# A change to a kernel

A Trainium2 kernel in raw Bass. Each change is traced through the code before it is run; then its result is given, and at the end why.

## The inputs

From the reference program:

~~~python
kernel_name = 'mk_flamingo_gated_d4_seqx_r8_42c45b'
~~~

The reference program's inputs, by name, type and shape:

~~~text
x: float32 [32, 128, 128]
ctx_1024: float32 [32, 128, 128]
mask_Bx1x1xS2_ik0: int32 [32, 1, 1, 128]
mask_1x1xSxS2_ff0: float32 [1, 1, 128, 128]
g_xattn: float32 [4]
g_ffn: float32 [4]
L0_xattn_Wq: float32 [128, 128]
L0_xattn_bq: float32 [128]
L0_xattn_Wk: float32 [128, 128]
L0_xattn_bk: float32 [128]
L0_xattn_Wv: float32 [128, 128]
L0_xattn_bv: float32 [128]
L0_xattn_Wo: float32 [128, 128]
L0_xattn_bo: float32 [128]
L0_ffn_router_w: float32 [8, 128]
L0_ffn_router_b: float32 [8]
L0_ffn_expert_weights: float32 [8, 128, 128]
L1_xattn_w_q: float32 [1024, 128]
L1_xattn_w_k: float32 [1024, 128]
L1_xattn_w_v: float32 [1024, 128]
L1_xattn_w_o: float32 [128, 1024]
L1_ffn_Wr: float32 [128, 8]
L1_ffn_W1: float32 [8, 128, 512]
L1_ffn_b1: float32 [8, 512]
L1_ffn_W2: float32 [8, 512, 128]
L1_ffn_b2: float32 [8, 128]
L2_xattn_Wq: float32 [128, 128]
L2_xattn_bq: float32 [128]
L2_xattn_Wk: float32 [128, 128]
L2_xattn_bk: float32 [128]
L2_xattn_Wv: float32 [128, 128]
L2_xattn_bv: float32 [128]
L2_xattn_Wo: float32 [128, 128]
L2_xattn_bo: float32 [128]
L2_ffn_rW1: float32 [128, 256]
L2_ffn_rb1: float32 [256]
L2_ffn_rW2: float32 [256, 4]
L2_ffn_rb2: float32 [4]
L2_ffn_We1: float32 [4, 128, 512]
L2_ffn_be1: float32 [4, 512]
L2_ffn_We2: float32 [4, 512, 128]
L2_ffn_be2: float32 [4, 128]
L3_xattn_Wq: float32 [128, 128]
L3_xattn_bq: float32 [128]
L3_xattn_Wk: float32 [128, 128]
L3_xattn_bk: float32 [128]
L3_xattn_Wv: float32 [8, 8]
L3_xattn_bv: float32 [8]
L3_xattn_Wo: float32 [128, 8]
L3_xattn_bo: float32 [128]
L3_ffn_w1: float32 [512, 128]
L3_ffn_conv_w: float32 [512, 1, 3]
L3_ffn_conv_b: float32 [512]
L3_ffn_w2: float32 [128, 512]
~~~

## The kernel

This version passes the check below. Parts that the changes do not touch are left out, as marked.

~~~python
import numpy as np
import concourse.bass as bass
from concourse import mybir
from contextlib import ExitStack
F32 = mybir.dt.float32
BF16 = mybir.dt.bfloat16
I32 = mybir.dt.int32
ALU = mybir.AluOpType
ACT = mybir.ActivationFunctionType
X_AXIS = mybir.AxisListType.X
NB, S, D = 32, 128, 128
NP = NB // 2
P = 128
H = 16
DK = D // H
DKW = 64
QUADS = H // 4
LN_EPS = 1e-5
NEG = -1.0e9
NEVER = -1.0e30
def wait(eng, sem, value):
    if isinstance(value, int) and value <= 0:
        return
    eng.wait_ge(sem, value)
# ... lines 25 to 54 left out
class Chain:
    def __init__(self, eng, sem):
        self.eng, self.sem, self.count = eng, sem, 0
    def __call__(self, ins):
        self.count += 1
        ins.then_inc(self.sem, 1)
        self.eng.wait_ge(self.sem, self.count)
def cols(t, b, n):
    return t[:, bass.ds(b * n, n)]
def keep_clock(nc, st, bank, n):
    for _ in range(n):
        nc.tensor.matmul(bank, st.identb[:, :], st.own_rows[:, 0:4, :].rearrange("p b k -> p (b k)"), start=True, stop=True)
class Loads:
    def __init__(self, nc, name):
        self.sem, self.total = nc.alloc_semaphore(f"loaded_{name}"), 0
    def __call__(self, eng, to, source):
        eng.dma_start(to, source).then_inc(self.sem, 16)
        self.total += 16
def weight_tiles(nc, st, sb):
    st.small = {}
# ... lines 75 to 77 left out
        st.small[layer] = dict(w_q=tile("w_q", [P, D]), w_k=tile("w_k", [P, D]), w_v=tile("w_v", [P, D]),
                               w_o=tile("w_o", [P, D]),
                               b_q=tile("b_q", [P, 1]), b_k=tile("b_k", [P, 1]), b_v=tile("b_v", [P, D]),
                               b_o=tile("b_o", [P, D]))
    shared = sb("early_weights_or_value_parts", [P, 3 * GB * QUADS * (4 * 32 + DK)])
    st.v_parts = shared[:, :].bitcast(BF16).rearrange("p (s u k) -> p s u k", s=3, k=4 * 32 + DK)
    st.wide = {n: shared[:, i * H * DKW:(i + 1) * H * DKW] for i, n in enumerate(("w_q", "w_k", "w_v", "w_o"))}
    st.linear = dict(w_e=shared[:, 4 * H * DKW:4 * H * DKW + 8 * D].rearrange("p (e d) -> p e d", d=D), w_r=sb("w_r_f0", [P, 8]),
                     b_r=sb("b_r_f0", [P, 8]))
    st.wide["w_o"] = st.wide["w_o"].rearrange("p (c n) -> p c n", n=D)
    st.capacity = dict(w_r=sb("w_r_f1", [P, 8]), b1=sb("b1_f1", [P, 8, 4]), b2=sb("b2_f1", [P, 8]))
    st.gelu = dict(r_w1=sb("r_w1_f2", [P, 2 * D]), r_w2=sb("r_w2_f2", [P, 2, 4]), r_b1=sb("r_b1_f2", [P, 2]),
                   r_b2=sb("r_b2_f2", [P, 4]), w1=sb("w1_f2", [P, 4, 512]), w2=sb("w2_f2", [P, 4, 4, D]),
                   b1=sb("b1_f2", [P, 16]), b2=sb("b2_f2", [P, 4 * D]))
    spare = sb("conv_weights_or_copies", [P, 8 * 512])
    st.early_spare = shared[:, 0:8 * 512].bitcast(BF16).rearrange("p (n k c) -> p n k c", n=2, k=8)
    st.conv_spare = spare[:, :].bitcast(BF16).rearrange("p (n k c) -> p n k c", n=2, k=8)
    st.conv = dict(w1=spare[:, 0:512], w2=spare[:, 512:1024], taps=spare[:, 1024:2560].rearrange("p (k h) -> p k h", k=3),
                   conv_b=sb("conv_b_f3", [P, 512]), w_tap=spare[:, 2560:4096].rearrange("p (k h) -> p k h", k=3),
                   w2_int=sb("w2_int_f3", [P, 4, D], BF16),
                   bias3=sb("bias3_f3", [P, 512], BF16), out_scale=sb("out_scale_f3", [P, 1]))
    st.loads = {n: Loads(nc, n) for n in ("attn0", "linear", "wide", "capacity", "attn2", "gelu", "attn3", "conv")}
def load_small(st, arg, eng, layer):
# ... lines 101 to 106 left out
    if layer == 3:
        for h in range(H):
            own = slice(h * DK, (h + 1) * DK)
# ... lines 110 to 150 left out
    load(eng, t["taps"][:, :, :].rearrange("p k h -> p (k h)"),
         arg["L3_ffn_conv_w"].rearrange("k h -> (k h)").partition_broadcast(P))
    load(eng, t["conv_b"][:, :], arg["L3_ffn_conv_b"].partition_broadcast(P))
def setup(nc, st, arg):
    with ExitStack() as ctx:
# ... lines 156 to 162 stand in the diff
        def _(sp):
            for c in range(4):
                sp.dma_start(st.x[:, c * chunk * D:(c + 1) * chunk * D].rearrange("p (b d) -> p b d", d=D),
                             arg["x"][c * chunk:(c + 1) * chunk].rearrange("b p d -> p b d")).then_inc(x_in[c], 16)
            sp.wait_ge(w_zero, 1)
            load_small(st, arg, sp, 0)
            load_linear(st, arg, sp)
        @block.gpsimd
        def _(pool):
            nc.gpsimd.memset(st.small[3]["w_v"][:, :], 0.0).then_inc(w_zero, 1)
            nc.gpsimd.memset(st.ident[:, :], 0.0)
# ... lines 174 to 181 stand in the diff
            nc.gpsimd.memset(st.ones_pad[:, 3 * DK:4 * DK], 1.0)
            nc.gpsimd.affine_select(out=st.ident[:, :], in_=st.ident[:, :], compare_op=ALU.not_equal, fill=1.0,
                                    base=0, pattern=[[-1, P]], channel_multiplier=1)
            nc.gpsimd.affine_select(out=st.tri[:, :], in_=st.tri[:, :], compare_op=ALU.is_gt, fill=0.0,
# ... lines 186 to 207 stand in the diff
            act.dma_start(st.gates[:, 4:8], arg["g_ffn"].partition_broadcast(P)).then_inc(g_in, 16)
            act.wait_ge(g_in, 32)
            nc.scalar.activation(st.tanh_g[:, :], st.gates[:, :], ACT.Tanh)
        @block.vector
        def _(dve):
            dve.wait_ge(consts, 1)
            nc.vector.tensor_copy(st.identb[:, :], st.ident[:, :])
# ... lines 215 to 218 left out
            nc.vector.tensor_reduce(st.ident32[:, :], st.ident[:, :].rearrange("p (g t) -> p t g", t=32), axis=X_AXIS, op=ALU.add)
def norm_scalars(nc, st, ctx, tag):
    chain, var_ready, std_ready, rstd_ready = (nc.alloc_semaphore(f"{n}_{tag}")
                                               for n in ("ln_chain", "ln_var", "ln_std", "ln_rstd"))
    s6 = st.stats[:, :].rearrange("p (b s) -> p b s", s=6)
    def on_vector(dve):
        link = Chain(dve, chain)
        t, var = st.ln_tmp, st.ln_var
        link(nc.vector.tensor_tensor(t[:, :], s6[:, :, 1], s6[:, :, 4], ALU.add))
# ... lines 228 to 230 left out
        link(nc.vector.tensor_tensor(var[:, :], s6[:, :, 2], s6[:, :, 5], ALU.add))
        link(nc.vector.tensor_scalar(var[:, :], var[:, :], 1.0 / D, LN_EPS, ALU.mult, ALU.add))
        nc.vector.scalar_tensor_tensor(out=var[:, :], in0=t[:, :], scalar=0.25, in1=var[:, :],
                                       op0=ALU.mult, op1=ALU.add).then_inc(var_ready, 1)
# ... lines 235 to 255 left out
def heads_apart(v_pad, r, odd):
    return v_pad[:, r, :].rearrange("p (u k) -> p u k", u=QUADS)[:, :, 0:128] \
        .rearrange("p u (j c) -> p u j c", c=32)[:, :, :, odd:2 * DK:2]
def attention_small(nc, st, arg, layer, mask=None, select=False):
    GW = GB * S
    KV0, TQ0 = (3, NG) if select else (EARLY, 2)
    with ExitStack() as ctx:
        def sb(n, shape, dt=F32):
            return ctx.enter_context(nc.sbuf_tensor(f"{n}_{layer}", shape, dt))
        def ps(n, width, dt=F32):
            return ctx.enter_context(nc.psum_tensor(f"{n}_{layer}", [P, width], dt))
        def sem(n):
            return nc.alloc_semaphore(f"{n}_{layer}")
        w_q, w_k, w_v, w_o, b_q, b_k, b_v, b_o = (st.small[layer][n] for n in "w_q w_k w_v w_o b_q b_k b_v b_o".split())
        loaded, n_loaded = st.loads[f"attn{layer}"].sem, st.loads[f"attn{layer}"].total
# ... lines 271 to 276 left out
        q_rep, k_rep = ([sb(f"{n}{i}", [P, 8, GW], BF16) for i in range(RING - 1)] + [spare[:, i, :, :]]
                        for i, n in enumerate(("q_rep", "k_rep")))
        v_pad, spread, ones_pad, ones_b, own_rows = st.v_pad, st.spread, st.ones_pad, st.ones_b, st.own_rows
        neg_max, rest = sb("neg_max", [P, 2, H]), sb("rest", [P, H])
# ... lines 281 to 298 left out
        scores = [ps("scores0", 8 * S), ps("scores1", 8 * S)]
# ... lines 300 to 302 left out
        lower, upper = slice(0, GW), slice(GW, 2 * GW)
        def kv_bank(c):
            if c >= KV0:
                return scores[1][:, upper], scores[0][:, upper]
# ... lines 307 to 310 left out
        ctx_in = [sem(f"ctx_in{i}") for i in range(CR)]
        k_copied, q_copied = ([sem(f"{n}{i}") for i in range(RING)] for n in ("k_copied", "q_copied"))
# ... lines 313 to 316 left out
        s = {n: sem(n) for n in names}
        moved, moved_last = [sem(f"moved{i}") for i in range(DENSE)], [sem(f"moved_last{u}") for u in range(2)]
        s_done, max_done = (s["s0_done"], s["s1_done"]), (s["max0_done"], s["max1_done"])
# ... lines 320 to 325 left out
        scale = 1.0 / np.sqrt(float(DK))
# ... lines 327 to 362 left out
        def gather_heads(eng, i, batches=(0, 1), halves=(0, 1)):
# ... lines 364 to 366 left out
            for half in halves:
                rows = slice(64 * half, 64 * half + 64)
# ... lines 369 to 424 left out
        def _(pool):
# ... lines 426 to 428 left out
            def add_bias(c):
# ... lines 430 to 432 left out
                p.tensor_tensor(xg, xg, b_o[:, :].unsqueeze(1).to_broadcast([P, GB, D]), ALU.add).then_inc(s["bias_added"], 1)
# ... lines 434 to 439 left out
            def values_apart(b):
                pool.wait_ge(s["v_ready"], b // GB + 1)
                wait(pool, s["sums_done"], b - 1)
                p.tensor_tensor(heads_apart(v_pad, b % 2, 0), cols(v_all, b % (VR * GB), D).rearrange("p (g j e) -> p g j e", g=QUADS, e=DK),
                                b_v[:, :].rearrange("p (g j e) -> p g j e", g=QUADS, e=DK), ALU.add).then_inc(s["vpad_ready"], 1)
            def split_max(b):
# ... lines 446 to 451 left out
                p.tensor_copy(high, neg).then_inc(s["split"], 1)
                pool.wait_ge(s["split"], 3 * b + 1)
                p.tensor_tensor(left, neg, high, ALU.subtract).then_inc(s["split"], 1)
                pool.wait_ge(s["split"], 3 * b + 2)
                p.tensor_copy(mid, left).then_inc(s["split"], 1)
                pool.wait_ge(s["split"], 3 * b + 3)
# ... lines 458 to 488 left out
        def _(pe):
# ... lines 490 to 506 left out
            fill = {"t": turn_queries, "q": queries, "k": keys, "v": values}
# ... lines 508 to 543 left out
            def score_heads(to, still, moving, b, pair, stop):
                at = slice(b % GB * S, b % GB * S + S)
                still, moving = still[b // GB % RING], moving[b // GB % RING]
                for j in range(4):
                    for half in range(2):
                        rows = slice(64 * half, 64 * half + 64)
# ... lines 550 to 553 left out
            def direct(b, pair):
# ... lines 555 to 569 left out
                wait(pe, max_done[pair], b)
# ... lines 571 to 606 left out
            def turn_shift(b):
# ... lines 608 to 610 left out
                wait(pe, s["x_done"], b - 2 if select else b - LATE - 1)
# ... lines 612 to 615 left out
            def contexts_and_sums(b, half):
# ... lines 617 to 619 left out
                if half == 0:
                    pe.wait_ge(s["vpad_ready"], b + 1)
                    wait(pe, s["both_done"], b - 1)
                    wait(pe, s["x_done"], b - LATE)
# ... lines 624 to 632 left out
            def contexts(b):
# ... lines 634 to 638 left out
                wait(pe, s["x_done"], b - 1)
                first = b % (2 * GB) * QUADS
                padded = [v_parts[:, part, first:first + QUADS, :].rearrange("p g k -> p (g k)") for part in range(3)]
                for g in range(QUADS):
                    for k, table in enumerate(padded):
                        for j in range(4):
                            nc.tensor.matmul(heads[b % 2][32 * j:32 * j + 32, 0:S],
# ... lines 646 to 648 left out
                                             skip_group_check=True)
            def sums(b):
# ... lines 651 to 658 left out
                nc.tensor.matmul(heads[b % 2][:, S:2 * S], own_rows[:, b % 8, :], dropped[:, b // 8, :],
                                 start=False, stop=True, skip_group_check=True).then_inc(s["sums_done"], 1)
# ... lines 661 to 701 left out
        def _(act):
            ln_scalar(act)
            if mask == "keys":
                rows = arg["key_mask"].rearrange("(b k) -> b k", k=S)
                for g in range(QUADS):
                    act.dma_start(key_int[quad_rows(g), :], rows).then_inc(s["mask_in"], 16)
# ... lines 708 to 711 left out
            def copy_turned(c):
                act.wait_ge(s["xt_done"], c + 1)
                wait(act, s["q_done"], c - 1)
                nc.scalar.activation(xn_t[:, c % 2, :], tq_bank(c)[0], ACT.Copy).then_inc(s["xnt_done"], 1)
# ... lines 716 to 728 left out
            def copy_values(c):
                act.wait_ge(s["v_done"], c + 1)
                wait(act, s["vpad_ready"], GB * (c - VR + 1))
                nc.scalar.activation(value_group(c), kv_bank(c)[1], ACT.Copy).then_inc(s["v_ready"], 1)
            def high_of(name, u, whole, parts):
# ... lines 734 to 736 left out
                nc.scalar.activation(parts[:, u % 2, 0, :], unit(whole, u), ACT.Copy).then_inc(s[name + "_high"], 1)
            def mid_of(name, u, whole, parts):
                act.wait_ge(s[name + "_rest"], u + 1)
                nc.scalar.activation(parts[:, u % 2, 1, :], unit(whole, u), ACT.Copy).then_inc(s[name + "_mid"], 1)
            def high_values(c):
                act.wait_ge(s["v_ready"], c + 1)
                wait(act, s["sums_done"], GB * (c - 1))
                nc.scalar.activation(part_of(c, 0), values_of(c), ACT.Copy).then_inc(s["high_done"], 1)
            def mid_values(c):
                act.wait_ge(s["rest_done"], c + 1)
                nc.scalar.activation(part_of(c, 1), values_of(c), ACT.Copy).then_inc(s["mid_done"], 1)
# ... lines 748 to 797 left out
            def exponents(b, pair):
# ... lines 799 to 803 left out
                nc.scalar.activation(probs[:, b % 2, pair, :], turned[:, :], ACT.Exp, **bias).then_inc(s["exp_done"], 1)
            def copy_shift(b):
# ... lines 806 to 809 left out
                nc.scalar.activation(shift[:, b % 2, :], shift_ps[b % 2], ACT.Copy).then_inc(s["shift_ready"], 1)
            def copy_heads(b):
# ... lines 812 to 817 left out
                nc.scalar.activation(both[:, i % DENSE, :, b % 2, :], heads[b % 2][:, 0:2 * S].rearrange("p (h k) -> p h k", h=2), ACT.Copy).then_inc(s["both_done"], 1)
# ... lines 819 to 842 left out
        def _(dve):
# ... lines 844 to 858 left out
            def add_values(c):
# ... lines 860 to 862 left out
                v.tensor_tensor(value_group(c).rearrange("p (u d) -> p u d", d=D), kv_bank(c)[1].rearrange("p (u d) -> p u d", d=D),
                                b_v[:, :].unsqueeze(1).to_broadcast([P, GB, D]), ALU.add).then_inc(s["v_ready"], 1)
# ... lines 865 to 872 left out
            v.tensor_scalar(scaled_bq[:, :], b_q[:, :], scale, None, ALU.mult).then_inc(s["bq_ready"], 1)
# ... lines 874 to 914 left out
            def maximum(b, pair):
# ... lines 916 to 919 left out
                v.tensor_reduce(neg_max[:, b % 2, 8 * pair:8 * pair + 8], scores[pair][:, :].rearrange("p (h k) -> p h k", k=S),
                                axis=X_AXIS, op=ALU.max, negate=True).then_inc(max_done[pair], 1)
# ... lines 922 to 938 left out
            def add_result(b):
# ... lines 940 to 944 left out
                v.scalar_tensor_tensor(out=xb, in0=result_of(b), scalar=gate, in1=xb, op0=ALU.mult,
                                       op1=ALU.add).then_inc(s["x_done"], 1)
            def statistics(b):
                if not real(b):
                    return
                dve.wait_ge(s["x_done"], b + 1)
# ... lines 951 to 979 left out
class Feed:
    def __init__(self, nc, st, ctx, tag, banks):
        self.nc, self.st, self.banks = nc, st, banks
        self.xn = ctx.enter_context(nc.sbuf_tensor(f"xn_{tag}", [P, 2, 2 * D], F32))
        self.xn_t = ctx.enter_context(nc.sbuf_tensor(f"xn_t_{tag}", [P, 2, 2 * S], F32))
        self.xn_done, self.xt_done, self.xnt_done = (
            nc.alloc_semaphore(f"{n}_{tag}") for n in ("xn_done", "xt_done", "xnt_done"))
    def vector(self, dve, p, r, base):
        wait(dve, self.xt_done, p + (base - 1))
        self.normalise(p, r).then_inc(self.xn_done, 1)
    def normalise(self, p, r):
        st = self.st
# ... lines 992 to 996 left out
    def tensor(self, pe, p, r, base):
        pe.wait_ge(self.xn_done, p + (base + 1))
        wait(pe, self.xnt_done, p + (base - 1))
# ... lines 1000 to 1003 left out
    def scalar(self, act, p, r, base, out=None):
        act.wait_ge(self.xt_done, p + (base + 1))
        self.nc.scalar.activation(self.xn_t[:, r, :] if out is None else out, self.banks[r][:, 0:2 * S], ACT.Copy) \
            .then_inc(self.xnt_done, 1)
class Router:
    def __init__(self, nc, ctx, tag, n_experts):
        self.nc, self.e, self.tag = nc, n_experts, tag
        def sb(n, width):
            return ctx.enter_context(nc.sbuf_tensor(f"{n}_{tag}", [P, width], F32))
# ... lines 1013 to 1025 left out
    def scalar(self, act):
        act.wait_ge(self.shifted, 1)
        self.nc.scalar.activation(self.left[:, :], self.prob[:, :], ACT.Exp).then_inc(self.exp_done, 1)
# ... lines 1029 to 1058 left out
def linear_experts(nc, st, arg):
    E, EPS = 8, 1e-10
    with ExitStack() as ctx:
        def sb(n, shape, dt=F32):
            return ctx.enter_context(nc.sbuf_tensor(f"{n}_f0", shape, dt))
        def ps(n):
            return ctx.enter_context(nc.psum_tensor(f"{n}_f0", [P, 512], F32))
        def sem(n):
            return nc.alloc_semaphore(f"{n}_f0")
# ... lines 1068 to 1074 left out
        const, logit_done, direct_done, scaled_done, z_done, x_done, weights_done, chain = (
            sem(n) for n in "const logit_done direct_done scaled_done z_done x_done weights_done chain".split())
        summed = [sem("summed0"), sem("summed1")]
        folded = [sem("folded0"), sem("folded1")]
# ... lines 1079 to 1089 left out
        def _(pool):
            router.pool(pool).then_inc(const, 1)
            def fold(p, r, half):
# ... lines 1093 to 1100 left out
                for u in range(2):
# ... lines 1102 to 1105 left out
                    last.then_inc(x_done, 1)
            pairs(pool, fold, NP)
        @block.tensor
        def _(pe):
            pe.wait_ge(st.loads["linear"].sem, st.loads["linear"].total)
# ... lines 1111 to 1141 left out
        def _(act):
# ... lines 1143 to 1146 left out
            def weigh(p, r, half):
                for u in range(2):
                    act.wait_ge(scaled_done, p * 2 + (u + 1))
                    wait(act, x_done, p * 2 + (u - 3))
                    for e in range(4):
                        last = nc.scalar.activation(z[:, r, u, e * D:(e + 1) * D], scaled[r][u][:, e * D:(e + 1) * D], ACT.Copy,
                                                    scale=weight_of(p, u, 4 + e))
# ... lines 1154 to 1156 left out
        def _(dve):
# ... lines 1158 to 1161 left out
            dve.wait_ge(st.loads["linear"].sem, st.loads["linear"].total)
# ... lines 1163 to 1180 left out
            def add_experts(p, r, half):
                for e in range(4):
                    for u in range(2):
# ... lines 1184 to 1188 left out
                        v.scalar_tensor_tensor(out=xb, in0=direct[r][u][:, e * D:(e + 1) * D], scalar=weight_of(p, u, e),
                                               in1=xb, op0=ALU.mult, op1=ALU.add).then_inc(summed[u], 1)
                if not (isinstance(p, int) and p == 0):
                    statistics(p - 1)
            def statistics(p):
                dve.wait_ge(x_done, p * 2 + 2)
# ... lines 1195 to 1198 left out
def capacity_experts(nc, st, arg):
# ... lines 1200 to 1203 left out
    with ExitStack() as ctx:
        def sb(n, shape, dt=F32):
            return ctx.enter_context(nc.sbuf_tensor(f"{n}_f1", shape, dt))
        def ps(n):
            return ctx.enter_context(nc.psum_tensor(f"{n}_f1", [P, 512], F32))
        def sem(n):
            return nc.alloc_semaphore(f"{n}_f1")
# ... lines 1211 to 1222 left out
        (const, logit_done, sel_done, xs_done, xs_copied, h_done, h_copied, y_done, y_copied, yb_done,
         row_done, row_copied, selg_done, out_done, x_scaled, chain, count_done) = (
            sem(n) for n in "const logit_done sel_done xs_done xs_copied h_done h_copied y_done y_copied "
            "yb_done row_done row_copied selg_done out_done x_scaled chain count_done".split())
        w_sem = [sem(f"w_ring{i}") for i in range(WR)]
# ... lines 1228 to 1253 left out
        def _(pe):
            pe.wait_ge(st.loads["capacity"].sem, st.loads["capacity"].total)
# ... lines 1256 to 1300 left out
            def rows(p, r):
                pe.wait_ge(yb_done, p + 1)
                pe.wait_ge(selg_done, p + 1)
                wait(pe, row_copied, 2 * p - 2)
                for u in range(2):
                    out = bank[2 * r + u]
                    for k in range(2):
                        part = slice((2 * u + k) * EC // 2, (2 * u + k + 1) * EC // 2)
                        nc.tensor.transpose(out[0:EC // 2, k * P:(k + 1) * P], y_pair[:, r, part], st.ident[:, :])
                        last = nc.tensor.transpose(out[0:EC // 2, (2 + k) * P:(3 + k) * P], select_g[:, r, part], st.ident[:, :])
                last.then_inc(row_done, 1)
# ... lines 1312 to 1324 left out
        def _(act):
# ... lines 1326 to 1337 left out
            act.wait_ge(st.loads["capacity"].sem, st.loads["capacity"].total)
# ... lines 1339 to 1347 left out
            def row_copy(p, r, half):
                act.wait_ge(row_done, p + 1)
                wait(act, out_done, p - 1)
                for u in range(2):
                    nc.scalar.activation(y_rows[:, r, u, :, :].rearrange("p a d -> p (a d)"), bank[2 * r + u][0:EC // 2, 0:2 * P],
                                         ACT.Copy)
                    nc.scalar.activation(scatter[:, r, u, :, :].rearrange("p a d -> p (a d)"),
                                         bank[2 * r + u][0:EC // 2, 2 * P:4 * P], ACT.Copy).then_inc(row_copied, 1)
            pairs(act, row_copy, NP)
        @block.vector
        def _(dve):
# ... lines 1359 to 1363 left out
            dve.wait_ge(st.loads["capacity"].sem, st.loads["capacity"].total)
# ... lines 1365 to 1385 left out
            for e in range(E):
                for h in range(2):
                    dve.wait_ge(y_done, 2 * e + h + 1)
                    v.tensor_scalar(y_slots[:, h * NB // 2:(h + 1) * NB // 2, e, :],
                                    bank[4 + h][:, 0:HALF].rearrange("p (b c) -> p b c", c=CAP), b2[:, e:e + 1], None,
                                    ALU.add).then_inc(y_copied, 1)
            def gated_selection(p, r):
# ... lines 1393 to 1395 left out
                v.tensor_tensor(select_g[:, r, :].rearrange("p (e c) -> p e c", c=CAP),
                                select[:, r, :].rearrange("p (e c) -> p e c", c=CAP),
                                cols(gate, p, 2 * E).unsqueeze(2).to_broadcast([P, 2 * E, CAP]), ALU.mult).then_inc(selg_done, 1)
            def residual(p, r):
                dve.wait_ge(out_done, p + 1)
                xp = cols(st.x, p, 2 * D)
                v.tensor_tensor(xp, bank[4 + r][:, 0:2 * D], xp, ALU.add).then_inc(x_scaled, 1)
# ... lines 1403 to 1407 left out
def conv_weights(nc, st, ctx, tot):
    HID = 512
    def sb(n, shape, dt=F32):
        return ctx.enter_context(nc.sbuf_tensor(f"{n}_cw", shape, dt))
    w1, w2, taps, conv_b, w_tap, w2_int, bias3, out_scale = (
        st.conv[n] for n in "w1 w2 taps conv_b w_tap w2_int bias3 out_scale".split())
# ... lines 1414 to 1419 left out
    def vector(dve, link):
        v = nc.vector
        dve.wait_ge(st.loads["conv"].sem, st.loads["conv"].total)
# ... lines 1423 to 1445 left out
def gelu_experts(nc, st, arg):
    E, HID, BLK = 4, 512, 4
    HC, NBLK, BT = HID // P, NB // 4, 4 * S
    with ExitStack() as ctx:
        def sb(n, shape, dt=F32):
            return ctx.enter_context(nc.sbuf_tensor(f"{n}_f2", shape, dt))
        def ps(n):
            return ctx.enter_context(nc.psum_tensor(f"{n}_f2", [P, 512], F32))
        def sem(n):
            return nc.alloc_semaphore(f"{n}_f2")
        r_w1, r_w2, r_b1, r_b2, w1, w2, b1, b2 = (st.gelu[n] for n in "r_w1 r_w2 r_b1 r_b2 w1 w2 b1 b2".split())
        loaded, n_loaded = st.loads["gelu"].sem, st.loads["gelu"].total
# ... lines 1458 to 1464 left out
        (const, xn_copied, r_done, r_gelu, logit_done, h_done, h_gelu, y_done, y_biased, x_sem, chain) = (
            sem(n) for n in "const xn_copied r_done r_gelu logit_done h_done h_gelu y_done y_biased x_sem chain".split())
# ... lines 1467 to 1566 left out
        def _(dve):
# ... lines 1568 to 1578 left out
            def add_block(k):
                for e in range(E):
# ... lines 1581 to 1583 left out
                    v.tensor_tensor(y_sum[:, e % 2, :].rearrange("p (j d) -> p j d", d=D),
                                    yb[e % 2][:, :].rearrange("p (j d) -> p j d", d=D),
                                    b2[:, e * D:(e + 1) * D].unsqueeze(1).to_broadcast([P, BLK, D]), ALU.add).then_inc(y_biased, 1)
# ... lines 1587 to 1589 left out
                    for j in range(BLK):
                        xb = st.x[:, bass.ds(k * BT + j * D, D)]
                        v.scalar_tensor_tensor(out=xb, in0=y_sum[:, e % 2, j * D:(j + 1) * D],
                                               scalar=weight[:, bass.ds(k * BLK * E + (j * E + e), 1)], in1=xb,
                                               op0=ALU.mult, op1=ALU.add).then_inc(x_sem, 1)
# ... lines 1595 to 1600 left out
def quantised_conv(nc, st, arg, out):
# ... lines 1602 to 1606 left out
    with ExitStack() as ctx:
        def sb(n, shape, dt=F32):
            return ctx.enter_context(nc.sbuf_tensor(f"{n}_f3", shape, dt))
        def sem(n):
            return nc.alloc_semaphore(f"{n}_f3")
# ... lines 1612 to 1615 left out
        amax, scale, inv = sb("amax", [P, NB]), sb("scale", [P, NB]), sb("inv", [P, NB])
# ... lines 1617 to 1626 left out
        (const, ln_ready, normed, amax_done, xq_done, xt_done, xqt_done, conv_done, silu_done, hround_done, hint_done, ht_done,
         hintt_done, y_done, x_done, chain, row_chain, scaled, stored) = (
            sem(n) for n in "const ln_ready normed amax_done xq_done xt_done xqt_done conv_done silu_done hround_done hint_done "
# ... lines 1630 to 1648 left out
        def _(sp):
            for first, end in stores:
                sp.wait_ge(x_done, end)
# ... lines 1652 to 1675 left out
        def _(pe):
# ... lines 1677 to 1682 left out
            def convolve(b):
# ... lines 1684 to 1687 left out
                nc.tensor.matmul(conv[b % 2][:, :], st.ones_b[:, :], bias3[:, :], start=False, stop=True).then_inc(conv_done, 1)
            def project(b):
                pe.wait_ge(hintt_done, b + 1)
                wait(pe, x_done, b - 1)
# ... lines 1692 to 1711 left out
        def _(act):
            ln_scalar(act)
            act.wait_ge(const, 1)
            def copy_rows(b):
                act.wait_ge(xt_done, b + 1)
                wait(act, conv_done, b - 1)
                nc.scalar.activation(xq_t[:, b % 2, 1:S + 1], xt_ps[b % 2][:, 0:S], ACT.Copy).then_inc(xqt_done, 1)
# ... lines 1719 to 1722 left out
            def to_integers(b):
                act.wait_ge(hround_done, b + 1)
                wait(act, ht_done, b - 1)
                nc.scalar.activation(h_int[:, b % 2, :], h_round[:, b % 2, :], ACT.Copy, bias=-MAGIC).then_inc(hint_done, 1)
            def copy_hidden(b):
                act.wait_ge(ht_done, b + 1)
                wait(act, y_done, b - 1)
                nc.scalar.activation(h_int_t[:, b % 2, :], ht_ps[b % 2][:, 0:HID], ACT.Copy).then_inc(hintt_done, 1)
# ... lines 1731 to 1740 left out
        def _(dve):
            ln_vector(dve)
            dve.sem_inc(ln_ready, 1)
            link = Chain(dve, chain)
            v = nc.vector
            def scales(k):
                own = slice(*groups[k])
                link(v.tensor_reduce(amax[:, own], xn_all[:, own.start * D:own.stop * D].rearrange("p (b d) -> p b d", d=D),
                                     axis=X_AXIS, op=ALU.max, apply_absolute_value=True))
                link(v.tensor_scalar(inv[:, own], amax[:, own], 1e-5, 1.0 / TOP, ALU.max, ALU.mult))
                return v.reciprocal(scale[:, own], inv[:, own])
# ... lines 1752 to 1754 left out
            def quantise(b):
                r = b % 2
                dve.wait_ge(silu_done, b + 1)
                link(v.tensor_reduce(hmax[:, r:r + 1], act_h[:, r, :], axis=X_AXIS, op=ALU.max, apply_absolute_value=True))
# ... lines 1759 to 1761 left out
                link(v.tensor_scalar(h_round[:, r, :], act_h[:, r, :], hscale[:, r:r + 1], MAGIC, ALU.mult, ALU.add))
                v.tensor_scalar(h_round[:, r, :], h_round[:, r, :], MAGIC + LOW, MAGIC + TOP, ALU.max, ALU.min) \
                    .then_inc(hround_done, 1)
                wait(dve, x_done, b - 3)
                v.tensor_scalar(hout[:, b % 4:b % 4 + 1], hmax[:, r:r + 1], out_scale[:, 0:1], None, ALU.mult).then_inc(scaled, 1)
            def residual(b):
# ... lines 1768 to 1770 left out
                v.scalar_tensor_tensor(out=xb, in0=y_ps[b % 2][:, 0:D], scalar=hout[:, b % 4:b % 4 + 1], in1=xb, op0=ALU.mult,
                                       op1=ALU.add).then_inc(x_done, 1)
# ... lines 1773 to 1789 left out
def attention_wide(nc, st, arg):
    layer, PAIR, OCT = 1, 2 * DKW, 2
    NO, CH = NB * OCT, 4
    with ExitStack() as ctx:
        def sb(n, shape, dt=F32):
            return ctx.enter_context(nc.sbuf_tensor(f"{n}_{layer}", shape, dt))
        def ps(n, width):
            return ctx.enter_context(nc.psum_tensor(f"{n}_{layer}", [P, width], F32))
        def sem(n):
            return nc.alloc_semaphore(f"{n}_{layer}")
        w_q, w_k, w_v, w_o = (st.wide[n] for n in ("w_q", "w_k", "w_v", "w_o"))
        ctx_t, xn, xn_t = sb("ctx_t", [P, 2, 2 * S]), sb("xn", [P, 2, 2 * D]), sb("xn_t", [P, 2, 2 * S])
        q_t, k_t = sb("q_t", [P, 2, 2 * CH, 2 * S]), sb("k_t", [P, 2, 2 * CH, 2 * S])
        v_sb = sb("v_sb", [P, 4, OCT, 8 * DKW])
# ... lines 1804 to 1814 stand in the diff
        block = ctx.enter_context(nc.Block())
        gate = st.tanh_g[:, layer:layer + 1]
        scale = 1.0 / float(np.sqrt(DKW))
        order = [("x", 0), ("k", 0), ("k", 1), ("k", 2), ("k", 3), ("q", 0), ("q", 1), ("q", 2), ("q", 3),
                 ("v", 0), ("v", 1), ("v", 2), ("v", 3)]
# ... lines 1820 to 1837 left out
        def rows(h):
            return slice(h * DKW, (h + 1) * DKW)
# ... lines 1840 to 1847 left out
        def _(pool):
            for n in range(NO):
                for h in range(2):
                    pool.wait_ge(s["inv_done"], 2 * n + h + 1)
                    p4 = probs[:, n % 2, h, :].rearrange("p (c k) -> p c k", k=S)
                    nc.gpsimd.tensor_tensor(p4, p4, inverse[:, n % 2, CH * h:CH * h + CH].unsqueeze(2).to_broadcast([P, CH, S]),
                                            ALU.mult).then_inc(s["prob_done"], 1)
        @block.tensor
        def _(pe):
            pe.wait_ge(st.loads["wide"].sem, st.loads["wide"].total)
            keep_clock(nc, st, y_ps[:, :], 8)
            def make(f):
                group, place = divmod(f, NF)
                kind, part = order[place]
                r, out = group % 2, made[f % 2]
# ... lines 1863 to 1883 left out
            def score(n):
                if not real(n):
                    return
                b, o = divmod(n, OCT)
                group, u = divmod(b, 2)
# ... lines 1889 to 1905 stand in the diff
                    return
                b, o = divmod(n, OCT)
                pe.wait_ge(s["pt_done"], 2 * n + 2)
                await_kept(pe, place_of(b // 2, "v", 2 * (b % 2) + o))
                wait(pe, s["heads_done"], n)
                for c in range(CH):
                    for h in range(2):
                        first = (2 * c + h) * DKW
                        last = nc.tensor.matmul(heads[rows(h), c * S:(c + 1) * S], v_sb[:, b % 4, o, first:first + DKW],
                                                probs_t[:, n % 2, :, (CH * h + c) * DKW:(CH * h + c + 1) * DKW], start=True, stop=True)
                last.then_inc(s["pv_done"], 1)
            def project_out(n):
# ... lines 1918 to 1920 left out
                pe.wait_ge(s["heads_done"], n + 1)
                if o == 0:
                    wait(pe, s["x_done"], b)
                for c in range(CH):
                    last = nc.tensor.matmul(y_ps[:, 0:D], heads_t[:, n % 2, c * S:(c + 1) * S], w_o[:, CH * o + c, :],
                                            start=(o == 0 and c == 0), stop=(o == OCT - 1 and c == CH - 1))
                last.then_inc(s["acc_done"], 1)
            def turn(n):
# ... lines 1929 to 1931 left out
                for h in range(2):
                    pe.wait_ge(s["prob_done"], 2 * n + h + 1)
                    for c in range(CH):
                        for r in range(2):
                            at = r * 512 + (CH * h + c) * DKW
                            last = nc.tensor.transpose(scores[n % 2][:, at:at + DKW], probs[rows(r), n % 2, h, c * S:(c + 1) * S],
                                                       st.ident[rows(r), rows(r)])
# ... lines 1939 to 1950 left out
        def _(act):
            ln_scalar(act)
            def keep(f):
# ... lines 1954 to 1957 left out
                act.wait_ge(s["made_done"], f + 1)
                if kind == "x":
                    if group >= 2:
                        act.wait_ge(s["made_done"], place_of(group - 2, "q", 3) + 1)
                    last = nc.scalar.activation(xn_t[:, group % 2, :], made[f % 2][:, 0:2 * S], ACT.Copy)
# ... lines 1963 to 1969 stand in the diff
                    return
                act.wait_ge(s["pv_done"], n + 1)
                wait(act, s["acc_done"], n - 1)
                nc.scalar.activation(heads_t[:, n % 2, :], heads[:, :], ACT.Copy).then_inc(s["heads_done"], 1)
# ... lines 1974 to 1985 stand in the diff
                todo = fills(n)
                for f in todo[:2]:
                    keep(f)
                context_copy(n - 1)
# ... lines 1990 to 1994 left out
        def _(dve):
# ... lines 1996 to 2007 left out
            def keep(f):
# ... lines 2009 to 2020 left out
                v.tensor_copy(to, made[f % 2][:, :]).then_inc(s["dve_kept"], 1)
            def copy_turned(n, h):
# ... lines 2023 to 2025 left out
                wait(dve, s["pv_done"], n - 1)
                v.tensor_copy(probs_t[:, n % 2, h, :], scores[n % 2][:, h * 512:h * 512 + 512]).then_inc(s["pt_done"], 1)
            def maximum(n):
                if not real(n):
# ... lines 2030 to 2037 stand in the diff
                dve.wait_ge(s["exp_done"], 2 * n + h + 1)
                wait(dve, s["prob_done"], 2 * (n - 2) + h + 1)
                v.reciprocal(inverse[:, n % 2, CH * h:CH * h + CH], row_sum[:, n % 2, CH * h:CH * h + CH]) \
                    .then_inc(s["inv_done"], 1)
            def add_result(b):
                dve.wait_ge(s["acc_done"], OCT * (b + 1))
                xb = cols(st.x, b, D)
                v.scalar_tensor_tensor(out=xb, in0=y_ps[:, 0:D], scalar=gate, in1=xb, op0=ALU.mult, op1=ALU.add) \
                    .then_inc(s["x_done"], 1)
# ... lines 2047 to 2052 stand in the diff
                for f in todo[:1]:
                    keep(f)
                invert(n, 1)
                for f in todo[1:2]:
                    keep(f)
# ... lines 2058 to 2069 left out
def query_selection(nc, st, ctx, b_q, squares, own_heads, norm_ps, turned_ps, rank_ps, dropped):
    def sb(n, shape):
        return ctx.enter_context(nc.sbuf_tensor(f"{n}_sel", shape, F32))
# ... lines 2073 to 2076 left out
    q2_done, norm_done, norm_read, turned_in, turned_out, tie_done, rank_done, chosen, masked, chain = (
        nc.alloc_semaphore(f"{n}_sel") for n in
        "q2_done norm_done norm_read turned_in turned_out tie_done rank_done chosen masked chain".split())
    rounds, last_of = (TOP_QUERIES - 1) // 8, (TOP_QUERIES - 1) % 8
    turn_at = {-1: 0, 8: 1}
    def norms(pe, c):
        pe.wait_ge(q2_done, c + 1)
        if c == 0:
            pe.wait_ge(masked, 2)
# ... lines 2086 to 2117 left out
    def start(dve):
        v = nc.vector
        v.memset(own_heads[:, :], 0.0).then_inc(masked, 1)
        dve.wait_ge(masked, 1)
        for r in range(2):
            last = v.tensor_reduce(own_heads[:, 7 * H:8 * H].rearrange("p (a r j) -> p r a j", a=2, r=2)[:, r],
                                   st.ident[:, 64 * r:64 * r + 64].rearrange("p (d a j) -> p a j d", a=2, j=4),
                                   axis=X_AXIS, op=ALU.add)
        last.then_inc(masked, 1)
    def vector(dve):
        v = nc.vector
        link = Chain(dve, chain)
# ... lines 2130 to 2134 left out
        def next_eight(half, k):
            source = [norm[:, 2 * half + i, :] if k == 0 else rest[:, i, (k - 1) % 2, :] for i in range(2)]
            link([v.max(top8[:, i, :], source[i]) for i in range(2)][-1])
            if k < rounds:
                link([v.match_replace(rest[:, i, k % 2, :], top8[:, i, :], source[i], NEVER) for i in range(2)][-1])
        def limits(half):
            limit = [top8[:, i, last_of:last_of + 1] for i in range(2)]
            link([v.tensor_scalar(above[:, i, :], norm[:, 2 * half + i, :], limit[i], None, ALU.is_gt) for i in range(2)][-1])
            link(v.tensor_reduce(count[:, :], above[:, :, :], axis=X_AXIS, op=ALU.add))
            link(v.tensor_scalar(count[:, :], count[:, :], -1.0, float(TOP_QUERIES), ALU.mult, ALU.add))
# ... lines 2145 to 2150 left out
        def ranks(half):
            dve.wait_ge(rank_done, half + 1)
            link(v.tensor_tensor(equal[:, :, :], rank_ps.rearrange("p (i q) -> p i q", q=S), equal[:, :, :], ALU.is_lt))
            link(v.tensor_tensor(above[:, :, :], above[:, :, :], equal[:, :, :], ALU.add))
            v.tensor_scalar(dropped[:, 2 * half:2 * half + 2, :], above[:, :, :], -BIG, BIG, ALU.mult, ALU.add).then_inc(chosen, 1)
# ... lines 2156 to 2179 left out
def program(nc, arg, out, stages=8):
    st = Persistent()
    with ExitStack() as ctx:
        def sb(n, shape, dt=F32):
            return ctx.enter_context(nc.sbuf_tensor(n, shape, dt))
        st.x = sb("x_state", [P, NB * D])
        st.stats = sb("ln_stats", [P, NB * 6])
        st.mean, st.rstd = sb("ln_mean", [P, NB]), sb("ln_rstd", [P, NB])
# ... lines 2188 to 2194 stand in the diff
        st.spread, st.ones_b = sb("spread", [P, 2, 4 * (S + 1)], BF16), sb("ones_b", [P, P], BF16)
        st.own_rows = sb("own_rows", [P, 8, P], BF16)
        weight_tiles(nc, st, sb)
        with nc.cleanup_on_exit():
            setup(nc, st, arg)
# ... lines 2200 to 2236 left out
def laid_out(name, a):
# ... lines 2238 to 2241 left out
    if name == "mask_1x1xSxS2_ff0":
        a = np.concatenate([np.roll(a if i < 2 else a.T, -32 * i, axis=0) for i in range(4)], axis=1)
# ... lines 2244 to 2263 left out
~~~

## The check

Each version is built for the chip and then run in the instruction-level simulator with its race detector on. The run must end, and the outputs must be finite and agree with the reference within bounds. A version can fail by a data race, a semaphore race, a deadlock, NaN or inf, wrong values, a read of memory that it has not written, or a refusal by the build. The simulator fills memory that was never written with NaN and refuses most reads of bytes that still belong to an earlier tile.

## Change 1, to the kernel above

~~~diff
--- before.py
+++ after.py
@@ -156,7 +156,7 @@
         def sem(n):
             return nc.alloc_semaphore(n)
         x_in, g_in, zeroed, consts = [sem(f"x_in{c}") for c in range(4)], sem("g_in"), sem("zeroed"), sem("consts")
-        w_zero, swapped = sem("w_zero"), sem("swapped")
+        w_zero, padded = sem("w_zero"), sem("padded")
         block = ctx.enter_context(nc.Block())
         chunk = NB // 4
         @block.sync
@@ -174,8 +174,7 @@
             nc.gpsimd.memset(st.tri[:, :], 1.0)
             nc.gpsimd.memset(st.ones[:, :], 1.0)
             nc.gpsimd.memset(st.row0[:, :], 1.0)
-            nc.gpsimd.memset(st.causal[:, :], 0.0)
-            nc.gpsimd.memset(st.causal_swapped[:, :], 0.0)
+            nc.gpsimd.memset(st.future[:, :], 0.0)
             nc.gpsimd.memset(st.own_rows[:, :, :], 0.0)
             nc.gpsimd.memset(st.ones_pad[:, :], 0.0).then_inc(zeroed, 1)
             pool.wait_ge(zeroed, 1)
@@ -186,22 +185,17 @@
                                     base=0, pattern=[[1, P]], channel_multiplier=-1)
             nc.gpsimd.affine_select(out=st.row0[:, :], in_=st.row0[:, :], compare_op=ALU.is_ge, fill=0.0,
                                     base=0, pattern=[[0, P]], channel_multiplier=-1)
-            nc.gpsimd.affine_select(out=st.causal[:, :], in_=st.causal[:, :], compare_op=ALU.is_ge, fill=NEVER,
+            nc.gpsimd.affine_select(out=st.future[:, :], in_=st.future[:, :], compare_op=ALU.is_ge, fill=-NEVER,
                                     base=0, pattern=[[-1, P]], channel_multiplier=1).then_inc(consts, 1)
             own = st.own_rows[:, :, :].rearrange("p b (j g e) -> p b j g e", j=4, g=4)
             nc.gpsimd.affine_select(out=own, in_=own, compare_op=ALU.not_equal, fill=1.0, base=0,
                                     pattern=[[-H, 8], [-1, 4], [-4, 4], [0, DK]], channel_multiplier=1)
             nc.gpsimd.memset(st.v_pad[:, :, :], 0.0)
             nc.gpsimd.memset(st.spread[:, :, :], 0.0)
-            nc.gpsimd.memset(st.ones_b[:, :], 1.0).then_inc(swapped, 1)
-            for half in range(2):
-                pool.wait_ge(swapped, half + 1)
-                if half == 0:
-                    nc.gpsimd.memset(heads_apart(st.v_pad, 0, 1), 1.0)
-                    nc.gpsimd.memset(heads_apart(st.v_pad, 1, 1), 1.0)
-                rows = slice(half * 64, half * 64 + 64)
-                nc.gpsimd.affine_select(out=st.causal_swapped[rows, :], in_=st.causal_swapped[rows, :], compare_op=ALU.is_ge,
-                                        fill=NEVER, base=64 - 64 * half, pattern=[[-1, P]], channel_multiplier=1).then_inc(swapped, 1)
+            nc.gpsimd.memset(st.ones_b[:, :], 1.0).then_inc(padded, 1)
+            pool.wait_ge(padded, 1)
+            nc.gpsimd.memset(heads_apart(st.v_pad, 0, 1), 1.0)
+            nc.gpsimd.memset(heads_apart(st.v_pad, 1, 1), 1.0)
         @block.scalar
         def _(act):
             act.dma_start(st.gates[:, 0:4], arg["g_xattn"].partition_broadcast(P)).then_inc(g_in, 16)
@@ -1804,11 +1798,12 @@
         neg_max, row_sum, inverse = (sb(n, [P, 2, 8]) for n in ("neg_max", "row_sum", "inverse"))
         probs, probs_t = sb("probs", [P, 2, 2, CH * S]), sb("probs_t", [P, 2, 2, CH * S])
         heads_t = sb("heads_t", [P, 2, CH * S])
+        masked = sb("masked", [P, 2, 2 * CH * S])
         scores = [ps("scores0", 2 * CH * S), ps("scores1", 2 * CH * S)]
         made = [ps("made0", 512), ps("made1", 512)]
         heads, y_ps = ps("heads", CH * S), ps("y_ps", CH * S)
         names = ("xn_done made_done act_kept dve_kept s_done max_done exp_done inv_done prob_done t_done pt_done pv_done "
-                 "heads_done acc_done x_done").split()
+                 "heads_done acc_done x_done chain").split()
         s = {n: sem(n) for n in names}
         ctx_in = [sem("ctx_in0"), sem("ctx_in1")]
         ln_vector, ln_scalar = norm_scalars(nc, st, ctx, layer)
@@ -1889,17 +1884,12 @@
                 await_kept(pe, place_of(group, "k", 3))
                 await_kept(pe, place_of(group, "q", 3))
                 wait(pe, s["pt_done"], 2 * n - 2)
-                for h, table in enumerate((st.causal, st.causal_swapped)):
-                    for r in range(2):
-                        nc.tensor.matmul(scores[n % 2][rows((r + h) % 2), h * 512:h * 512 + 512], st.identb[rows(r), rows(r)],
-                                         table[rows(r), :].unsqueeze(1).to_broadcast([DKW, CH, S]), start=True, stop=False,
-                                         skip_group_check=True)
                 for c in range(CH):
                     for h in range(2):
                         last = nc.tensor.matmul(scores[n % 2][:, h * 512 + c * S:h * 512 + (c + 1) * S],
                                                 q_t[rows(h), group % 2, CH * o + c, u * S:(u + 1) * S],
                                                 k_t[rows(h), group % 2, CH * o + c, u * S:(u + 1) * S],
-                                                start=False, stop=(c == CH - 1), skip_group_check=True)
+                                                start=(c == 0), stop=(c == CH - 1), skip_group_check=True)
                 last.then_inc(s["s_done"], 1)
             def contexts(n):
                 if not real(n):
@@ -1963,7 +1953,7 @@
                 else:
                     wait(act, s["s_done"], 4 * (group - 1))
                     last = nc.scalar.activation(q_t[:, group % 2, 2 * part:2 * part + 2, :].rearrange("p c q -> p (c q)"),
-                                                made[f % 2][:, :], ACT.Copy, scale=scale)
+                                                made[f % 2][:, :], ACT.Copy, scale=-scale)
                 last.then_inc(s["act_kept"], 1)
             def context_copy(n):
                 if not real(n):
@@ -1974,12 +1964,12 @@
             def exponents(n, h):
                 if not real(n):
                     return
-                act.wait_ge(s["max_done"], n + 1)
+                act.wait_ge(s["max_done"], 2 * n + h + 1)
                 wait(act, s["t_done"], 2 * (n - 2) + h + 1)
                 for c in range(CH):
                     i = CH * h + c
                     last = nc.scalar.activation(probs[:, n % 2, h, c * S:(c + 1) * S],
-                                                scores[n % 2][:, i * S:(i + 1) * S], ACT.Exp,
+                                                masked[:, n % 2, i * S:(i + 1) * S], ACT.Exp, scale=-1.0,
                                                 bias=neg_max[:, n % 2, i:i + 1], accum_out=row_sum[:, n % 2, i:i + 1])
                 last.then_inc(s["exp_done"], 1)
             for n in range(-4, NO + 1):
@@ -2030,8 +2020,11 @@
                     return
                 dve.wait_ge(s["s_done"], n + 1)
                 wait(dve, s["exp_done"], 2 * (n - 2) + 2)
-                v.tensor_reduce(neg_max[:, n % 2, :], scores[n % 2][:, :].rearrange("p (h k) -> p h k", k=S),
-                                axis=X_AXIS, op=ALU.max, negate=True).then_inc(s["max_done"], 1)
+                for h in range(2):
+                    half = masked[:, n % 2, h * 512:h * 512 + 512].rearrange("p (c k) -> p c k", k=S)
+                    link(v.tensor_tensor(half, scores[n % 2][:, h * 512:h * 512 + 512].rearrange("p (c k) -> p c k", k=S),
+                                         st.future[:, :].unsqueeze(1).to_broadcast([P, CH, S]), ALU.add))
+                    v.tensor_reduce(neg_max[:, n % 2, CH * h:CH * h + CH], half, axis=X_AXIS, op=ALU.min).then_inc(s["max_done"], 1)
             def invert(n, h):
                 if not real(n):
                     return
@@ -2047,6 +2040,7 @@
             def statistics(b):
                 dve.wait_ge(s["x_done"], b + 1)
                 v.bn_stats(cols(st.stats, b, 6), cols(st.x, b, D))
+            link = Chain(dve, s["chain"])
             normalise(0)
             for n in range(-4, NO + 2):
                 todo = fills(n)
@@ -2188,7 +2182,7 @@
         st.ln_tmp, st.ln_var = sb("ln_tmp", [P, NB]), sb("ln_var", [P, NB])
         st.ident, st.identb = sb("ident", [P, P]), sb("identb", [P, P], BF16)
         st.ones, st.tri = sb("ones", [P, P]), sb("tri", [P, P])
-        st.row0, st.causal, st.causal_swapped = (sb(n, [P, P], BF16) for n in ("row0", "causal", "causal_swapped"))
+        st.row0, st.future = sb("row0", [P, P], BF16), sb("future", [P, P])
         st.ident32 = sb("ident32", [P, 32])
         st.gates, st.tanh_g = sb("gates", [P, 8]), sb("tanh_g", [P, 8])
         st.v_pad, st.ones_pad = sb("v_pad", [P, 2, QUADS * APART]), sb("ones_pad", [P, 32 + 3 * DK], BF16)
~~~

### Trace

1. Hunks in order.
- Setup: semaphore `swapped` becomes `padded`; `causal` and `causal_swapped` (bf16) give way to `future` (fp32), filled with `-NEVER` where p-k<0. The half loop on Pool becomes one wait and two memsets of `v_pad`.
- `attention_wide` allocations: new `masked` [P,2,1024] fp32 and semaphore `chain`.
- `score`: mask matmuls go; data matmuls take `start=(c == 0)`.
- `keep` on ScalarE: q scaled by `-scale`.
- `exponents`: waits `max_done` at 2n+h+1, reads `masked`, `scale=-1.0`.
- `maximum`: per half, an add into `masked` and a min reduction, two increments of `max_done`.
- `link` is created before the loop; `program` allocates `future`.

2. Setup on Pool. `memset(st.future, 0.0)` precedes the `ones_pad` memset that increments `zeroed`, and `pool.wait_ge(zeroed, 1)` precedes the select, exactly in the slot `causal` had. Does a Pool core read another core's bytes here? Both instructions cover all partitions with the same core split, and each core works on its own 16 partitions. The select keeps 0 where p-k>=0 and writes +1e30 elsewhere, and carries `then_inc(consts, 1)`. The only waiter printed asks for 1. This part holds.

3. `v_pad`. The sequence is memset to 0, spread, `ones_b` with `padded` at 1, wait 1, then the odd-head memsets. Total increments are 1 and the wait asks 1. Formerly `wait_ge(swapped, 2)` followed the odd memsets; now nothing on Pool follows them inside the block. Could a later reader see them unfinished? The same block ends with `nc.scalar.activation(st.tanh_g...)` and the `ident32` reduction, neither carrying an increment, and both feed other engines later; the Block's exit therefore has to cover completion of last instructions. The exit code itself is not printed. Old increments of `swapped` to 3 had no waiter elsewhere in print.

4. Score matmuls. `scores[n%2]` is 1024 fp32, two banks; h picks the bank through `h * 512`. Trip c=0,h=0: `start` clears the bits of bank 0 on all four quadrants, since q_t gives 128 output partitions, and writes columns 0..127. c=0,h=1 does so for bank 1. At c=1 (columns 128..255) `start=False`: bits there are clear, so the value overwrites. At c=3, columns 384..511, the same. No start in a bank comes after its first, so no partial is lost; each column range is written once, so nothing stale is added. The PSUM page of the Trainium skill states this per-column overwrite where the bit is clear.

5. Row tiles. h=0 contracts partitions 0..63 into bank 0, h=1 contracts 64..127 into bank 1. Different row tiles never share a bank. The transposes in `turn` use `rows(r)` into `at = r * 512`, so row tile r again goes to bank r. No conflict arises between scores and turns.

6. Arithmetic. Copy with `-scale` makes q negative, so PSUM holds -s. `masked` = -s for k<=p, and 1e30 for k>p (s vanishes in fp32 beside 1e30). The min is min(-s) = -max(s); row p always has k=p, so the min is finite and ordinary. Exp computes exp(-masked + neg_max) = exp(s - max) for allowed keys; for the others exp(-1e30 - max) = 0. `accum_out` sums those. Row 0 gives only k=0, sum 1. Is partition the query? The stationary operand is q_t, so output partitions are queries, and `pattern=[[-1, P]], channel_multiplier=1` keeps p>=k. The values agree with the old mask.

7. Is q scaled anywhere else? The VectorE `keep` ends in a plain `tensor_copy`, without a scale, while the q branch stands in ScalarE's `keep`. Which parts VectorE keeps lies in omitted lines; a q part copied there would already have lacked `scale`.

8. VectorE chain. For h=0, `tensor_tensor` reads one PSUM operand and `future` from SBUF, so the one-PSUM-input rule holds; `link` increments `chain` and waits, so the reduction sees finished data. For n=0 the counts are 1, 2; for n=1, 3, 4; for the last n=63, 127, 128. `link` is bound before the loop that first calls `maximum`, and negative n return before using it. A min reduction over a [P,4,128] view gives 4 values, matching `CH * h:CH * h + CH`.

9. `max_done`. n=0: 1 then 2; `exponents(0,0)` waits 1, `(0,1)` waits 2. n=31: waits 63, 64, produced 63, 64. n=63: 127, 128. All increments come from one in-order engine. No other printed waiter on the wide `max_done` remains.

10. Reuse of `masked`. At n=2, VectorE overwrites slot 0; `wait(exp_done, 2*(n-2)+2)` = 2 demands both exponents of n=0. For n=0 and 1 the value is <=0 after n=0 gives -2 and n=1 gives 0, both skipped on fresh slots. `neg_max` shares this guard. At n=63 the wait is 124, that is, item 61 finished.

11. Scores reused by `turn`. Its h=0 transposes write both banks. `prob_done` at 2n+1 alone follows `exponents(n,0)`, which now requires only the first reduction. Could VectorE still read bank 1 for h=1? In the old code ScalarE's h=1 exponent read that same bank, and nothing in `prob_done` 2n+1 covered it, so the three omitted lines must hold an ordering there, and their text is not visible. If that ordering reaches `exp_done` 2n+2, then it reaches `max_done` 2n+2 and thus the bank 1 read, since `link` waited on it. The next `score` waits `pt_done` 2n-2, after the turned copies of n-2. VectorE's reads of scores[n%2] stand after `s_done` n+1. The visible chain is sound; this access depends on the unseen lines.

12. Cycles. VectorE's adds need `s_done` and older `exp_done` only, as before, and `chain` needs its own previous instruction. ScalarE's waits are weaker for h=0. No new cycle.

13. Space and names. `masked` adds 8 KiB per partition; `future` at 512 B equals the two removed bf16 tables. The printed wide tiles come to about 82 KiB with it, and the printed persistent ones to about 100 KiB, leaving over 20 KiB under the usable 208. One more semaphore is allocated; `chain_1` and `masked_1` clash with no printed name. Whether omitted lines still name `st.causal` is not visible.

14. Weighing. Values, bits, counts and slot reuse all close. The riskiest new access is VectorE's read of bank 1 of `scores[n % 2]` beside `turn`; it closes through `act.wait_ge(s["max_done"], 2 * n + h + 1)` as soon as `turn` follows both exponents. Left over are unseen uses of removed names and the semaphore count. The forecast is a pass.

Verdict before the run: it passes the check (chance of passing: 85 in 100).

### Result

The version passed the check. It also gave the right result on a Trainium2 chip.

## Why change 1 passed

A near version produced NaN or inf:

~~~text
NonfiniteError: inverse_0 has 16384 nonfinite elements, 100%
~~~

From that version to this one:

~~~diff
--- before.py
+++ after.py
@@ -157,5 +157,5 @@
             return nc.alloc_semaphore(n)
         x_in, g_in, zeroed, consts = [sem(f"x_in{c}") for c in range(4)], sem("g_in"), sem("zeroed"), sem("consts")
-        w_zero = sem("w_zero")
+        w_zero, padded = sem("w_zero"), sem("padded")
         block = ctx.enter_context(nc.Block())
         chunk = NB // 4
@@ -193,5 +193,8 @@
             nc.gpsimd.memset(st.v_pad[:, :, :], 0.0)
             nc.gpsimd.memset(st.spread[:, :, :], 0.0)
-            nc.gpsimd.memset(st.ones_b[:, :], 1.0)
+            nc.gpsimd.memset(st.ones_b[:, :], 1.0).then_inc(padded, 1)
+            pool.wait_ge(padded, 1)
+            nc.gpsimd.memset(heads_apart(st.v_pad, 0, 1), 1.0)
+            nc.gpsimd.memset(heads_apart(st.v_pad, 1, 1), 1.0)
         @block.scalar
         def _(act):
~~~

The easiest place to break was the removed `for half in range(2)` loop on Pool. It built `causal_swapped`, but under `if half == 0:` it also held `nc.gpsimd.memset(heads_apart(st.v_pad, 0, 1), 1.0)` and its twin for slot 1, which have nothing to do with the mask. The version keeps both, after `pool.wait_ge(padded, 1)`.

The near version drops them. Odd columns of `v_pad` then keep the zero of `nc.gpsimd.memset(st.v_pad[:, :, :], 0.0)`, since `values_apart` writes only `heads_apart(v_pad, b % 2, 0)`. Probabilities times those columns give 0 where ones give the softmax row sum, and the reciprocal is infinite. That fits `inverse_0 has 16384 nonfinite elements, 100%`: every element, in layer 0, although the mask edit is in layer 1. The line that forms `inverse_0` is left out, so the last link is likely rather than printed. The deciding rule comes from the code: the ones must be in the odd columns before the first contexts.

In the wide layer, the mask moves to an fp32 add in SBUF. `start=(c == 0)` clears each bank once; by the PSUM page, later columns then overwrite. The minimum of -s, with `scale=-1.0`, gives exp(s - max). The chip run was also right.

The trace in hindsight. The forecast was right. Steps 4, 6 and 9 carry the wide layer: one start per bank, signs that agree, and `max_done` at 127 and 128 for n=63. Step 3 found the kept memsets, but tested only their ordering and never said that they supply the ones for the row sums, the point the near run exposes. Step 3 also rested on the unprinted Block exit, step 7 on unseen `keep` lines, step 11 on three omitted lines of `turn`, and step 13 on unprinted constants and unseen uses of `causal`. The pass settles the names, the space and the build, and shows no race in the simulator; the chip run gave right values.

To carry over. When a change deletes a loop that built a removed table, list every other write inside the loop and find who reads it, in every layer: here two memsets of ones fed another layer's softmax sums.
